# A change to a kernel

A Trainium2 kernel in raw Bass. Each change is traced through the code before it is run; then its result is given, and at the end why.

## The inputs

The reference program's inputs, by name, type and shape:

~~~text
r_x_dense: float32 [512, 13]
r_x_sparse: int32 [512, 26]
L0_rec_emb_tables: float32 [26, 12500, 32]
L0_rec_lin_tables: float32 [26, 12500]
L0_rec_W0: float32 [845, 1024]
L0_rec_b0: float32 [1024]
L0_rec_W1: float32 [1024, 512]
L0_rec_b1: float32 [512]
L0_rec_W2: float32 [512, 256]
L0_rec_b2: float32 [256]
L0_rec_Wout: float32 [256, 1]
L0_rec_bout: float32 [1]
~~~

## The kernel

This version passes the check below.

~~~python
from contextlib import ExitStack
import concourse.bass as bass
from concourse import mybir
ALU = mybir.AluOpType
ACT = mybir.ActivationFunctionType
AX = mybir.AxisListType
F32 = mybir.dt.float32
I32 = mybir.dt.int32
P = 128
BLOCK = 32
BANK = 512
QUADS = 6
SLICES = QUADS + 1
TAIL_SLICE = QUADS
ORDER = [TAIL_SLICE] + list(range(QUADS))
GROUPS = [range(0, 4), range(4, 8), range(8, 12)]
TAILS = range(12, 16)
QUARTERS = P // BLOCK
def pair_column(group, pair):
    before = sum(len(g) // 2 * (2 * QUADS + 1) for g in GROUPS[:group])
    return before + pair - GROUPS[group][0] // 2
def quad_column(group, quad, block):
    blocks = GROUPS[group]
    return pair_column(group, blocks[0] // 2) + len(blocks) // 2 + quad * len(blocks) + block - blocks[0]
def tail_column(quad, block):
    first = sum(len(g) // 2 * (2 * QUADS + 1) for g in GROUPS)
    return first + len(TAILS) // 2 + (block - TAILS[0]) * QUADS + quad
def deepfm(nc, table, slots, w0, w1, w2, dense_t, columns, tail_bias, tail_out, out):
    rows, ROW = table.shape
    D = ROW - 1
    BATCH = out.shape[0]
    EXTRA = dense_t.shape[0]
    IN, H1 = w0.shape
    H2, H3 = w2.shape
    PAIR = P // 2
    TAIL = PAIR + EXTRA
    FEATURES = (IN - EXTRA) // D
    VOCAB = rows // FEATURES
    BLOCKS = BATCH // BLOCK
    PAIRS = BLOCKS // 2
    GATHERS = slots.shape[2]
    FIRST = pair_column(1, GROUPS[1][0] // 2)
    M1, M2, M3 = H1 // P, H2 // P, H3 // P
    assert D == BLOCK and QUADS * P + TAIL == IN and H3 == 2 * P
    B1, B2 = 0, M2
    WOUT = B2 + M3
    BOUT = WOUT + M3
    SEL = BOUT + 1
    COLUMNS = columns.shape[1]
    with ExitStack() as ctx:
        def sb(name, shape, dt=F32):
            return ctx.enter_context(nc.sbuf_tensor(name, shape, dt))
        def ps(name, shape):
            return ctx.enter_context(nc.psum_tensor(name, shape, F32))
        def sem(name):
            return ctx.enter_context(nc.semaphore(name))
        slot = sb("slot", [P, 2, GATHERS], I32)
        wrap = sb("wrap", [P, GATHERS])
        wrapped = sb("wrapped", [P, GATHERS])
        low = sb("low", [P, GATHERS])
        row_id = sb("row_id", [P, GATHERS], I32)
        quad_rows = sb("quad_rows", [P, QUADS, BLOCKS, ROW])
        pair_rows = sb("pair_rows", [P, PAIRS, ROW])
        x_t = sb("x_t", [P, SLICES, BATCH])
        w0_sb = sb("w0_sb", [P, SLICES, H1])
        w1_sb = sb("w1_sb", [P, M1, H2])
        w2_sb = sb("w2_sb", [P, M2, H3])
        col = sb("col", [P, COLUMNS])
        weight = sb("weight", [P, 3])
        warm = sb("warm", [1, 1])
        h1 = sb("h1", [P, M1, BATCH])
        h2 = sb("h2", [P, M2, BATCH])
        h3 = sb("h3", [P, M3, BATCH])
        quad_squares = sb("quad_squares", [P, BLOCKS, QUADS, D])
        pair_squares = sb("pair_squares", [P, PAIRS, D])
        quad_sq = sb("quad_sq", [P, BLOCKS])
        pair_sq = sb("pair_sq", [P, PAIRS])
        quad_lin = sb("quad_lin", [P, BLOCKS])
        part = sb("part", [P, BLOCKS])
        pair_part = sb("pair_part", [P, PAIRS])
        wide = sb("wide", [P, BATCH])
        emb_sum = sb("emb_sum", [P, BATCH])
        bias_row = sb("bias_row", [P, H2 + H3])
        first_one = sb("first_one", [P, BLOCK])
        out_weight = sb("out_weight", [P, H3 // QUARTERS])
        r1 = sb("r1", [P, len(TAILS), H1 // QUARTERS])
        r2 = sb("r2", [P, len(TAILS), H2 // QUARTERS])
        h1_t = sb("h1_t", [P, len(TAILS), M1, BLOCK])
        h2_t = sb("h2_t", [P, len(TAILS), M2, BLOCK])
        r3 = sb("r3", [P, len(TAILS), H3 // QUARTERS])
        dnn = sb("dnn", [P, len(TAILS)])
        s_sq = sb("s_sq", [P, BATCH])
        probs = sb("probs", [1, BATCH])
        ps1 = ps("ps1", [P, M1 // 2, 2, BANK // 2])
        ps2 = ps("ps2", [P, M2 // 2, 2, BANK // 2])
        ps3 = ps("ps3", [P, M3, BANK // 2])
        ps_row = ps("ps_row", [P, BANK])
        slot_loaded = [sem(f"slot_loaded{n}") for n in range(2)]
        col_loaded = sem("col_loaded")
        dense_loaded = sem("dense_loaded")
        w0_loaded = [sem(f"w0_loaded{k}") for k in range(SLICES)]
        w1_loaded = [sem(f"w1_loaded{k}") for k in range(2)]
        w2_loaded = sem("w2_loaded")
        warm_set = sem("warm_set")
        weight_set = sem("weight_set")
        id_step = sem("id_step")
        ids_ready = sem("ids_ready")
        gathered = [[sem(f"gathered{g}_{k}") for k in range(SLICES)] for g in range(len(GROUPS))]
        x_ready = sem("x_ready")
        l0_done = sem("l0_done")
        h1_ready = sem("h1_ready")
        l1_done = sem("l1_done")
        h2_ready = sem("h2_ready")
        l2_done = sem("l2_done")
        h3_ready = sem("h3_ready")
        squares_ready = sem("squares_ready")
        emb_step = sem("emb_step")
        emb_sum_ready = sem("emb_sum_ready")
        lin_ready = sem("lin_ready")
        part_ready = sem("part_ready")
        pair_part_ready = sem("pair_part_ready")
        part_full = sem("part_full")
        wide_ready = sem("wide_ready")
        s_done = sem("s_done")
        s_sq_ready = sem("s_sq_ready")
        logit_done = sem("logit_done")
        probs_ready = sem("probs_ready")
        stored = sem("stored")
        zeroed = sem("zeroed")
        one_set = sem("one_set")
        tail_bias_loaded = sem("tail_bias_loaded")
        tail_out_loaded = sem("tail_out_loaded")
        tail_pairs = sem("tail_pairs")
        tail_gathered = [[sem(f"tail_gathered{b}_{q}") for q in range(QUADS)] for b in TAILS]
        tail_x_ready = [sem(f"tail_x_ready{b}") for b in TAILS]
        tail_l0_done = sem("tail_l0_done")
        r1_ready = sem("r1_ready")
        h1_t_ready = sem("h1_t_ready")
        tail_l1_done = sem("tail_l1_done")
        r2_ready = sem("r2_ready")
        h2_t_ready = sem("h2_t_ready")
        tail_l2_done = sem("tail_l2_done")
        dnn_ready = sem("dnn_ready")
        tail_emb_step = sem("tail_emb_step")
        tail_emb_ready = sem("tail_emb_ready")
        tail_squares = sem("tail_squares")
        tail_lin = sem("tail_lin")
        tail_pair_part = sem("tail_pair_part")
        tail_part = sem("tail_part")
        tail_part_full = sem("tail_part_full")
        tail_s_done = sem("tail_s_done")
        tail_s_sq = sem("tail_s_sq")
        tail_logit = sem("tail_logit")
        tail_probs = sem("tail_probs")
        tail_l0 = [ps1[:, n, 0, :] for n in range(2)]
        tail_l1 = [ps1[:, 2 + n, 0, 0:H2 // QUARTERS] for n in range(2)]
        tail_l2 = [ps2[:, n, 0, 0:H3 // QUARTERS] for n in range(2)]
        tail_s = ps3[0:BLOCK, 0, 0:D]
        tail_row = ps_row[0:1, 0:BLOCK]
        tail_cols = [slice(b * BLOCK, (b + 1) * BLOCK) for b in TAILS]
        def cols(group):
            blocks = GROUPS[group]
            return slice(blocks[0] * BLOCK, (blocks[-1] + 1) * BLOCK)
        block = ctx.enter_context(nc.Block())
        @block.sync
        def _(sp):
            for n, some in enumerate((slice(0, FIRST), slice(FIRST, GATHERS))):
                sp.dma_start(slot[:, :, some], slots[:, :, some]).then_inc(slot_loaded[n], 16)
            sp.dma_start(x_t[PAIR:TAIL, TAIL_SLICE, :], dense_t).then_inc(dense_loaded, 16)
            sp.dma_start(w0_sb[0:TAIL, TAIL_SLICE, :], w0[QUADS * P:IN, :]).then_inc(w0_loaded[TAIL_SLICE], 16)
            sp.dma_start(col[:], columns).then_inc(col_loaded, 16)
            for k in range(QUADS):
                sp.dma_start(w0_sb[:, k, :], w0[k * P:k * P + P, :]).then_inc(w0_loaded[k], 16)
            w1_rows = w1.rearrange("(m p) n -> p m n", p=P)
            half = M1 // 2
            for n in range(2):
                sp.dma_start(w1_sb[:, n * half:(n + 1) * half, :], w1_rows[:, n * half:(n + 1) * half, :]
                             ).then_inc(w1_loaded[n], 16)
            sp.dma_start(w2_sb[:], w2.rearrange("(m p) n -> p m n", p=P)).then_inc(w2_loaded, 16)
            sp.dma_start(out_weight[:], tail_out).then_inc(tail_out_loaded, 16)
            sp.wait_ge(zeroed, 3)
            sp.dma_start(bias_row[0:1, :], tail_bias).then_inc(tail_bias_loaded, 16)
            whole = out.rearrange("(a b) -> a b", a=1)
            grouped = TAILS[0] * BLOCK
            sp.wait_ge(probs_ready, len(GROUPS))
            sp.dma_start(whole[:, 0:grouped], probs[:, 0:grouped]).then_inc(stored, 16)
            sp.wait_ge(tail_probs, len(TAILS))
            sp.dma_start(whole[:, grouped:], probs[:, grouped:]).then_inc(stored, 16)
            sp.wait_ge(stored, 32)
        @block.gpsimd
        def _(pool):
            def gather(done, dst, at):
                pool.indirect_dma_start(
                    out=dst, out_offset=None, in_=table,
                    in_offset=bass.IndirectOffsetOnAxis(ap=row_id[:, at:at + 1], axis=0),
                ).then_inc(done, 16)
            for g, blocks in enumerate(GROUPS):
                if g < 2:
                    pool.wait_ge(ids_ready, g + 1)
                for pair in range(blocks[0] // 2, blocks[-1] // 2 + 1):
                    gather(gathered[g][TAIL_SLICE], pair_rows[:, pair, :], pair_column(g, pair))
                for q in range(QUADS):
                    for b in blocks:
                        gather(gathered[g][q], quad_rows[:, q, b, :], quad_column(g, q, b))
            for pair in range(TAILS[0] // 2, PAIRS):
                gather(tail_pairs, pair_rows[:, pair, :], tail_column(0, TAILS[0]) - PAIRS + pair)
            for n, b in enumerate(TAILS):
                for q in range(QUADS):
                    gather(tail_gathered[n][q], quad_rows[:, q, b, :], tail_column(q, b))
        @block.vector
        def _(dve):
            nc.vector.memset(warm[:], 0.0).then_inc(warm_set, 1)
            nc.vector.memset(weight[:, 0:1], 1.0).then_inc(weight_set, 1)
            nc.vector.memset(weight[:, 1:2], 0.5 * BLOCK / P).then_inc(weight_set, 1)
            nc.vector.memset(weight[:, 2:3], 0.5).then_inc(weight_set, 1)
            def row_ids(piece, some):
                raw, row0 = slot[:, 0, some], slot[:, 1, some]
                dve.wait_ge(slot_loaded[piece], 16)
                nc.vector.tensor_scalar(wrap[:, some], raw, 0.0, float(VOCAB), ALU.is_lt, ALU.mult
                                        ).then_inc(id_step, 1)
                nc.vector.scalar_tensor_tensor(low[:, some], raw, float(VOCAB - 1), row0, ALU.min, ALU.add
                                               ).then_inc(id_step, 1)
                dve.wait_ge(id_step, 3 * piece + 2)
                nc.vector.tensor_tensor(wrapped[:, some], wrap[:, some], low[:, some], ALU.add
                                        ).then_inc(id_step, 1)
                dve.wait_ge(id_step, 3 * piece + 3)
                nc.vector.tensor_tensor(row_id[:, some], wrapped[:, some], row0, ALU.max).then_inc(ids_ready, 1)
            def turn_slice(g, k):
                blocks = GROUPS[g]
                if k == TAIL_SLICE:
                    dve.wait_ge(gathered[g][k], len(blocks) // 2 * 16)
                    both = x_t[0:PAIR, k, cols(g)].rearrange("p (n h b) -> p n h b", h=2, b=BLOCK)
                    pairs = slice(blocks[0] // 2, blocks[-1] // 2 + 1)
                    nc.vector.transpose(both[:, :, 0, :], pair_rows[0:PAIR, pairs, 0:D])
                    nc.vector.transpose(both[:, :, 1, :], pair_rows[PAIR:P, pairs, 0:D]).then_inc(x_ready, 1)
                else:
                    dve.wait_ge(gathered[g][k], len(blocks) * 16)
                    nc.vector.transpose(x_t[:, k, cols(g)].rearrange("p (n b) -> p n b", b=BLOCK),
                                        quad_rows[:, k, blocks[0]:blocks[-1] + 1, 0:D]).then_inc(x_ready, 1)
            def sum_group(g):
                blocks = GROUPS[g]
                some = slice(blocks[0], blocks[-1] + 1)
                pairs = slice(blocks[0] // 2, blocks[-1] // 2 + 1)
                dve.wait_ge(x_ready, (g + 1) * SLICES)
                nc.vector.tensor_reduce(emb_sum[:, cols(g)], x_t[:, 0:QUADS, cols(g)].rearrange("p q b -> p b q"),
                                        AX.X, ALU.add).then_inc(emb_step, 1)
                nc.vector.tensor_reduce(quad_lin[:, some], quad_rows[:, :, some, D].rearrange("p q n -> p n q"),
                                        AX.X, ALU.add).then_inc(lin_ready, 1)
                dve.wait_ge(emb_step, g + 1)
                nc.vector.tensor_tensor(emb_sum[0:PAIR, cols(g)], emb_sum[0:PAIR, cols(g)],
                                        x_t[0:PAIR, TAIL_SLICE, cols(g)], ALU.add).then_inc(emb_sum_ready, 1)
                dve.wait_ge(lin_ready, g + 1)
                dve.wait_ge(squares_ready, g + 1)
                nc.vector.scalar_tensor_tensor(part[:, some], quad_sq[:, some], -0.5, quad_lin[:, some],
                                               ALU.mult, ALU.add).then_inc(part_ready, 1)
                nc.vector.scalar_tensor_tensor(pair_part[:, pairs], pair_sq[:, pairs], -0.5, pair_rows[:, pairs, D],
                                               ALU.mult, ALU.add).then_inc(pair_part_ready, 1)
                dve.wait_ge(part_ready, g + 1)
                dve.wait_ge(pair_part_ready, g + 1)
                by_half = part[:, some].rearrange("p (n h) -> p n h", h=2)
                for h in range(2):
                    rows_ = slice(h * PAIR, (h + 1) * PAIR)
                    nc.vector.tensor_tensor(by_half[rows_, :, h], by_half[rows_, :, h], pair_part[rows_, pairs],
                                            ALU.add).then_inc(part_full, 1)
                dve.wait_ge(part_full, 2 * (g + 1))
                nc.vector.tensor_tensor(wide[:, cols(g)].rearrange("p (n b) -> p n b", b=BLOCK),
                                        part[:, some].unsqueeze(2).to_broadcast([P, len(blocks), BLOCK]),
                                        col[:, SEL:SEL + len(blocks) * BLOCK].rearrange("p (n b) -> p n b", b=BLOCK),
                                        ALU.mult).then_inc(wide_ready, 1)
            row_ids(0, slice(0, FIRST))
            row_ids(1, slice(FIRST, GATHERS))
            nc.vector.memset(bias_row[:], 0.0).then_inc(zeroed, 1)
            nc.vector.memset(first_one[:], 0.0).then_inc(zeroed, 1)
            nc.vector.memset(s_sq[:, TAILS[0] * BLOCK:], 0.0).then_inc(zeroed, 1)
            dve.wait_ge(zeroed, 3)
            nc.vector.memset(first_one[0:1, :], 1.0).then_inc(one_set, 1)
            dve.wait_ge(col_loaded, 16)
            for g in range(len(GROUPS)):
                for k in ORDER:
                    turn_slice(g, k)
                sum_group(g)
            def turn_tail(n, quads):
                for q in quads:
                    dve.wait_ge(tail_gathered[n][q], 16)
                    nc.vector.transpose(x_t[:, q, tail_cols[n]], quad_rows[:, q, TAILS[n], 0:D]
                                        ).then_inc(tail_x_ready[n], 1)
            def sum_tail(n):
                b, half, pair = TAILS[n], n % 2, TAILS[n] // 2
                rows_ = slice(half * PAIR, (half + 1) * PAIR)
                dve.wait_ge(tail_x_ready[n], SLICES)
                nc.vector.tensor_reduce(emb_sum[:, tail_cols[n]],
                                        x_t[:, 0:QUADS, tail_cols[n]].rearrange("p q b -> p b q"),
                                        AX.X, ALU.add).then_inc(tail_emb_step, 1)
                nc.vector.tensor_reduce(quad_lin[:, b:b + 1], quad_rows[:, :, b:b + 1, D].rearrange("p q n -> p n q"),
                                        AX.X, ALU.add).then_inc(tail_lin, 1)
                dve.wait_ge(tail_emb_step, n + 1)
                nc.vector.tensor_tensor(emb_sum[0:PAIR, tail_cols[n]], emb_sum[0:PAIR, tail_cols[n]],
                                        x_t[0:PAIR, TAIL_SLICE, tail_cols[n]], ALU.add).then_inc(tail_emb_ready, 1)
                dve.wait_ge(tail_lin, n + 1)
                dve.wait_ge(tail_squares, n + 1)
                nc.vector.scalar_tensor_tensor(part[:, b:b + 1], quad_sq[:, b:b + 1], -0.5, quad_lin[:, b:b + 1],
                                               ALU.mult, ALU.add).then_inc(tail_part, 1)
                if half == 0:
                    nc.vector.scalar_tensor_tensor(pair_part[:, pair:pair + 1], pair_sq[:, pair:pair + 1], -0.5,
                                                   pair_rows[:, pair, D:D + 1], ALU.mult, ALU.add
                                                   ).then_inc(tail_pair_part, 1)
                dve.wait_ge(tail_part, n + 1)
                dve.wait_ge(tail_pair_part, n // 2 + 1)
                nc.vector.tensor_tensor(part[rows_, b:b + 1], part[rows_, b:b + 1], pair_part[rows_, pair:pair + 1],
                                        ALU.add).then_inc(tail_part_full, 1)
            dve.wait_ge(tail_pairs, len(TAILS) // 2 * 16)
            for n, b in enumerate(TAILS):
                h = n % 2
                nc.vector.transpose(x_t[0:PAIR, TAIL_SLICE, tail_cols[n]],
                                    pair_rows[h * PAIR:(h + 1) * PAIR, b // 2, 0:D]).then_inc(tail_x_ready[n], 1)
            turn_tail(0, range(QUADS))
            dve.wait_ge(tail_out_loaded, 16)
            for n in range(len(TAILS)):
                more = n + 1 < len(TAILS)
                if more:
                    turn_tail(n + 1, [0])
                for part_ in range(2):
                    dve.wait_ge(r1_ready, 2 * n + part_ + 1)
                    nc.vector.transpose(h1_t[:, n, part_ * M1 // 2:(part_ + 1) * M1 // 2, :],
                                        r1[:, n, part_ * P:(part_ + 1) * P].rearrange("p (c i) -> p c i", i=BLOCK)
                                        ).then_inc(h1_t_ready, 1)
                if more:
                    turn_tail(n + 1, [1, 2])
                sum_tail(n)
                dve.wait_ge(r2_ready, n + 1)
                nc.vector.transpose(h2_t[:, n], r2[:, n, :].rearrange("p (c i) -> p c i", i=BLOCK)
                                    ).then_inc(h2_t_ready, 1)
                if more:
                    turn_tail(n + 1, [3])
                dve.wait_ge(tail_l2_done, n + 1)
                nc.vector.scalar_tensor_tensor(r3[:, n, :], tail_l2[n % 2], 0.0, out_weight[:], ALU.max, ALU.mult,
                                               accum_out=dnn[:, n:n + 1]).then_inc(dnn_ready, 1)
                if more:
                    turn_tail(n + 1, [4, 5])
        @block.tensor
        def _(pe):
            def layer(ps_, w, m, k, rhs, start, stop):
                return nc.tensor.matmul(ps_, w[0:rhs.shape[0], k, m * P:m * P + P], rhs,
                                        start=start, stop=stop, skip_group_check=True)
            def multiply_group(g):
                width = len(GROUPS[g]) * BLOCK
                l0_out = [ps1[:, m // 2, m % 2, 0:width] for m in range(M1)]
                l1_out = [ps2[:, m // 2, m % 2, 0:width] for m in range(M2)]
                l2_out = [ps3[:, m, 0:width] for m in range(M3)]
                emb_sum_out = ps1[:, 0, 1, P:P + width]
                logit_row = ps_row[0:1, 0:width]
                for i, k in enumerate(ORDER):
                    if g == 0:
                        pe.wait_ge(w0_loaded[k], 16)
                    pe.wait_ge(x_ready, g * SLICES + i + 1)
                    n = TAIL if k == TAIL_SLICE else P
                    for m in range(M1):
                        mm = layer(l0_out[m], w0_sb, m, k, x_t[0:n, k, cols(g)],
                                   start=(i == 0 and m % 2 == 0), stop=(i == SLICES - 1))
                        if i == SLICES - 1 and m % 2 == 1:
                            mm.then_inc(l0_done, 1)
                early = M1 // 2
                for k in range(early):
                    if g == 0 and k == 0:
                        pe.wait_ge(w1_loaded[0], 16)
                    if k % 2 == 0:
                        pe.wait_ge(h1_ready, g * (M1 // 2) + k // 2 + 1)
                    for m in range(M2):
                        layer(l1_out[m], w1_sb, m, k, h1[:, k, cols(g)],
                              start=(k == 0 and m % 2 == 0), stop=False)
                if g == 0:
                    pe.wait_ge(w1_loaded[1], 16)
                for m in range(M2):
                    for k in range(early, M1):
                        if m == 0 and k % 2 == 0:
                            pe.wait_ge(h1_ready, g * (M1 // 2) + k // 2 + 1)
                        mm = layer(l1_out[m], w1_sb, m, k, h1[:, k, cols(g)],
                                   start=False, stop=(k == M1 - 1))
                    mm.then_inc(l1_done, 1)
                pe.wait_ge(emb_sum_ready, g + 1)
                nc.tensor.matmul(emb_sum_out, col[:, SEL:SEL + P], emb_sum[:, cols(g)],
                                 start=True, stop=True).then_inc(s_done, 1)
                if g == 0:
                    pe.wait_ge(w2_loaded, 16)
                for k in range(M2):
                    pe.wait_ge(h2_ready, g * M2 + k + 1)
                    for m in range(M3):
                        mm = layer(l2_out[m], w2_sb, m, k, h2[:, k, cols(g)],
                                   start=(k == 0 and m == 0), stop=(k == M2 - 1))
                mm.then_inc(l2_done, 1)
                pe.wait_ge(wide_ready, g + 1)
                nc.tensor.matmul(logit_row, weight[:, 0:1], wide[:, cols(g)], start=True, stop=False,
                                 skip_group_check=True)
                pe.wait_ge(s_sq_ready, g + 1)
                nc.tensor.matmul(logit_row, weight[:, 1:2], s_sq[:, cols(g)], start=False, stop=False,
                                 skip_group_check=True)
                for k in range(M3):
                    pe.wait_ge(h3_ready, g * M3 + k + 1)
                    mm = nc.tensor.matmul(logit_row, col[:, WOUT + k:WOUT + k + 1], h3[:, k, cols(g)],
                                          start=False, stop=(k == M3 - 1), skip_group_check=True)
                mm.then_inc(logit_done, 1)
            pe.wait_ge(dense_loaded, 16)
            pe.wait_ge(col_loaded, 16)
            pe.wait_ge(weight_set, 3)
            for g in range(len(GROUPS)):
                multiply_group(g)
            def quarter(weights, j):
                return weights.rearrange("p (c j i) -> p j c i", j=QUARTERS, i=BLOCK)[:, j]
            def in_quarter(ps_, j):
                return ps_[j * BLOCK:(j + 1) * BLOCK, :].rearrange("p (c i) -> p c i", i=BLOCK)
            def tail_l0_slices(n, places):
                for i in places:
                    k = ORDER[i]
                    rows_ = TAIL if k == TAIL_SLICE else P
                    pe.wait_ge(tail_x_ready[n], i + 1)
                    for j in range(QUARTERS):
                        mm = nc.tensor.matmul(in_quarter(tail_l0[n % 2], j), x_t[0:rows_, k, tail_cols[n]],
                                              quarter(w0_sb[0:rows_, k, :], j), start=(i == 0), stop=(i == SLICES - 1),
                                              skip_group_check=True)
                    if i == SLICES - 1:
                        mm.then_inc(tail_l0_done, 1)
            def tail_l1_all(n):
                for j in range(QUARTERS):
                    nc.tensor.matmul(in_quarter(tail_l1[n % 2], j), first_one[:], quarter(bias_row[:, 0:H2], j),
                                     start=True, stop=False, skip_group_check=True)
                for c in range(M1):
                    if c % (M1 // 2) == 0:
                        pe.wait_ge(h1_t_ready, 2 * n + c // (M1 // 2) + 1)
                    for j in range(QUARTERS):
                        mm = nc.tensor.matmul(in_quarter(tail_l1[n % 2], j), h1_t[:, n, c, :],
                                              quarter(w1_sb[:, c, :], j), start=False, stop=(c == M1 - 1),
                                              skip_group_check=True)
                mm.then_inc(tail_l1_done, 1)
            def tail_l2_all(n):
                for j in range(QUARTERS):
                    nc.tensor.matmul(in_quarter(tail_l2[n % 2], j), first_one[:], quarter(bias_row[:, H2:], j),
                                     start=True, stop=False, skip_group_check=True)
                pe.wait_ge(h2_t_ready, n + 1)
                for c in range(M2):
                    for j in range(QUARTERS):
                        mm = nc.tensor.matmul(in_quarter(tail_l2[n % 2], j), h2_t[:, n, c, :],
                                              quarter(w2_sb[:, c, :], j), start=False, stop=(c == M2 - 1),
                                              skip_group_check=True)
                mm.then_inc(tail_l2_done, 1)
            def tail_sum(n):
                pe.wait_ge(tail_emb_ready, n + 1)
                nc.tensor.matmul(tail_s, col[:, SEL:SEL + BLOCK], emb_sum[:, tail_cols[n]], start=True, stop=True
                                 ).then_inc(tail_s_done, 1)
            def tail_logits(n):
                if n == 0:
                    pe.wait_ge(probs_ready, len(GROUPS))
                else:
                    pe.wait_ge(tail_probs, n)
                pe.wait_ge(tail_part_full, n + 1)
                nc.tensor.matmul(tail_row, part[:, TAILS[n]:TAILS[n] + 1], col[:, SEL:SEL + BLOCK],
                                 start=True, stop=False, skip_group_check=True)
                pe.wait_ge(tail_s_sq, n + 1)
                nc.tensor.matmul(tail_row, weight[:, 2:3], s_sq[:, tail_cols[n]], start=False, stop=False,
                                 skip_group_check=True)
                pe.wait_ge(dnn_ready, n + 1)
                nc.tensor.matmul(tail_row, dnn[:, n:n + 1], col[:, SEL:SEL + BLOCK],
                                 start=False, stop=True, skip_group_check=True).then_inc(tail_logit, 1)
            pe.wait_ge(one_set, 1)
            pe.wait_ge(tail_bias_loaded, 16)
            tail_l0_slices(0, range(SLICES))
            for n in range(len(TAILS)):
                more = n + 1 < len(TAILS)
                if more:
                    tail_l0_slices(n + 1, [0, 1])
                tail_l1_all(n)
                if more:
                    tail_l0_slices(n + 1, [2, 3])
                tail_sum(n)
                tail_l2_all(n)
                if more:
                    tail_l0_slices(n + 1, [4])
                tail_logits(n)
                if more:
                    tail_l0_slices(n + 1, [5, 6])
        @block.scalar
        def _(act):
            def square_group(g):
                blocks = GROUPS[g]
                for pair in range(blocks[0] // 2, blocks[-1] // 2 + 1):
                    nc.scalar.activation(pair_squares[:, pair, :], pair_rows[:, pair, 0:D], ACT.Square,
                                         accum_out=pair_sq[:, pair:pair + 1])
                for b in blocks:
                    done = nc.scalar.activation(quad_squares[:, b], quad_rows[:, :, b, 0:D], ACT.Square,
                                                accum_out=quad_sq[:, b:b + 1])
                done.then_inc(squares_ready, 1)
            def activate_group(g):
                width = len(GROUPS[g]) * BLOCK
                for m in range(M1 // 2):
                    act.wait_ge(l0_done, g * (M1 // 2) + m + 1)
                    nc.scalar.activation(h1[:, 2 * m:2 * m + 2, cols(g)], ps1[:, m, :, 0:width], ACT.Relu
                                         ).then_inc(h1_ready, 1)
                act.wait_ge(x_ready, (g + 1) * SLICES)
                square_group(g)
                for m in range(M2):
                    act.wait_ge(l1_done, g * M2 + m // 2 * 2 + 2)
                    nc.scalar.activation(h2[:, m, cols(g)], ps2[:, m // 2, m % 2, 0:width], ACT.Relu,
                                         bias=col[:, B1 + m:B1 + m + 1]).then_inc(h2_ready, 1)
                act.wait_ge(s_done, g + 1)
                nc.scalar.activation(s_sq[:, cols(g)], ps1[:, 0, 1, P:P + width], ACT.Square).then_inc(s_sq_ready, 1)
                act.wait_ge(l2_done, g + 1)
                for m in range(M3):
                    nc.scalar.activation(h3[:, m, cols(g)], ps3[:, m, 0:width], ACT.Relu,
                                         bias=col[:, B2 + m:B2 + m + 1]).then_inc(h3_ready, 1)
                act.wait_ge(logit_done, g + 1)
                nc.scalar.activation(probs[:, cols(g)], ps_row[0:1, 0:width], ACT.Sigmoid,
                                     bias=col[0:1, BOUT:BOUT + 1]).then_inc(probs_ready, 1)
            act.wait_ge(warm_set, 1)
            nc.scalar.activation(warm[:], warm[:], ACT.Sigmoid)
            act.wait_ge(col_loaded, 16)
            for g in range(len(GROUPS)):
                activate_group(g)
            for n, b in enumerate(TAILS):
                act.wait_ge(tail_l0_done, n + 1)
                for part_ in range(2):
                    half = slice(part_ * P, (part_ + 1) * P)
                    nc.scalar.activation(r1[:, n, half], tail_l0[n % 2][:, half], ACT.Relu).then_inc(r1_ready, 1)
                act.wait_ge(tail_x_ready[n], SLICES)
                if n % 2 == 0:
                    nc.scalar.activation(pair_squares[:, b // 2, :], pair_rows[:, b // 2, 0:D], ACT.Square,
                                         accum_out=pair_sq[:, b // 2:b // 2 + 1])
                nc.scalar.activation(quad_squares[:, b], quad_rows[:, :, b, 0:D], ACT.Square,
                                     accum_out=quad_sq[:, b:b + 1]).then_inc(tail_squares, 1)
                act.wait_ge(tail_l1_done, n + 1)
                nc.scalar.activation(r2[:, n, :], tail_l1[n % 2], ACT.Relu).then_inc(r2_ready, 1)
                act.wait_ge(zeroed, 3)
                act.wait_ge(tail_s_done, n + 1)
                nc.scalar.activation(s_sq[0:BLOCK, tail_cols[n]], tail_s, ACT.Square).then_inc(tail_s_sq, 1)
                act.wait_ge(tail_logit, n + 1)
                nc.scalar.activation(probs[:, tail_cols[n]], tail_row, ACT.Sigmoid,
                                     bias=col[0:1, BOUT:BOUT + 1]).then_inc(tail_probs, 1)
def kernel(r_x_dense, r_x_sparse, L0_rec_emb_tables, L0_rec_lin_tables, L0_rec_W0, L0_rec_b0,
           L0_rec_W1, L0_rec_b1, L0_rec_W2, L0_rec_b2, L0_rec_Wout, L0_rec_bout):
    import numpy as np
    import concourse.bacc as bacc
    from concourse.bass_utils import run_bass_kernel_spmd
    emb, lin = np.asarray(L0_rec_emb_tables), np.asarray(L0_rec_lin_tables)
    features, vocab, d = emb.shape
    batch = r_x_sparse.shape[0]
    per_quad = P // BLOCK
    blocks = batch // BLOCK
    table = np.concatenate([emb, lin[:, :, None]], axis=2).reshape(features * vocab, d + 1)
    def by_gather(x):
        x = x.reshape(blocks, BLOCK, features).transpose(0, 2, 1)
        columns = []
        for group in GROUPS:
            for pair in range(group[0] // 2, group[-1] // 2 + 1):
                columns.append(x[2 * pair:2 * pair + 2, QUADS * per_quad:, :].reshape(P))
            for q in range(QUADS):
                for b in group:
                    columns.append(x[b, q * per_quad:(q + 1) * per_quad, :].reshape(P))
        for pair in range(TAILS[0] // 2, blocks // 2):
            columns.append(x[2 * pair:2 * pair + 2, QUADS * per_quad:, :].reshape(P))
        for b in TAILS:
            for q in range(QUADS):
                columns.append(x[b, q * per_quad:(q + 1) * per_quad, :].reshape(P))
        return np.stack(columns, axis=1)
    first_row = np.broadcast_to(np.arange(0, features * vocab, vocab, dtype=np.int32), (batch, features))
    slots = np.stack([by_gather(np.asarray(r_x_sparse)), by_gather(first_row)], axis=1)
    def in_columns(v):
        return np.asarray(v).reshape(-1, P).T
    bout = np.broadcast_to(np.asarray(L0_rec_bout).reshape(1, 1), (P, 1))
    sel = np.tile(np.eye(BLOCK, dtype=np.float32), (per_quad, per_quad))
    columns = np.concatenate([in_columns(L0_rec_b1), in_columns(L0_rec_b2), in_columns(L0_rec_Wout), bout, sel], axis=1)
    dense = np.asarray(r_x_dense)
    arrays = {
        "table": table, "slots": slots,
        "w0": np.concatenate([np.asarray(L0_rec_W0), np.asarray(L0_rec_b0)[None, :]], axis=0),
        "w1": np.asarray(L0_rec_W1), "w2": np.asarray(L0_rec_W2),
        "dense_t": np.concatenate([dense.T, np.ones((1, batch), dense.dtype)], axis=0), "columns": columns,
        "tail_bias": np.concatenate([np.asarray(L0_rec_b1), np.asarray(L0_rec_b2)])[None, :],
        "tail_out": np.repeat(np.asarray(L0_rec_Wout).reshape(-1, per_quad, BLOCK).transpose(1, 0, 2).reshape(per_quad, -1),
                              BLOCK, axis=0),
    }
    arrays = {k: np.ascontiguousarray(a) for k, a in arrays.items()}
    nc = bacc.Bacc("TRN2", target_bir_lowering=False, num_devices=1)
    args = [nc.dram_tensor(k, a.shape, mybir.dt.from_np(a.dtype), kind="ExternalInput").ap()
            for k, a in arrays.items()]
    out = nc.dram_tensor("out", (batch,), F32, kind="ExternalOutput").ap()
    deepfm(nc, *args, out)
    r = run_bass_kernel_spmd(nc, [arrays], core_ids=[0])
    return r.results[0]["out"]
~~~

## The check

Each version is built for the chip and then run in the instruction-level simulator with its race detector on. The run must end, and the outputs must be finite and agree with the reference within bounds. A version can fail by a data race, a semaphore race, a deadlock, NaN or inf, wrong values, a read of memory that it has not written, or a refusal by the build. The simulator fills memory that was never written with NaN and refuses most reads of bytes that still belong to an earlier tile.

## Change 1, to the kernel above

~~~diff
--- before.py
+++ after.py
@@ -13,8 +13,8 @@
 SLICES = QUADS + 1
 TAIL_SLICE = QUADS
 ORDER = [TAIL_SLICE] + list(range(QUADS))
-GROUPS = [range(0, 4), range(4, 8), range(8, 12)]
-TAILS = range(12, 16)
+GROUPS = [range(0, 4), range(4, 8)]
+TAILS = range(8, 16)
 QUARTERS = P // BLOCK
 def pair_column(group, pair):
     before = sum(len(g) // 2 * (2 * QUADS + 1) for g in GROUPS[:group])
@@ -22,9 +22,11 @@
 def quad_column(group, quad, block):
     blocks = GROUPS[group]
     return pair_column(group, blocks[0] // 2) + len(blocks) // 2 + quad * len(blocks) + block - blocks[0]
+def tail_pair_column(pair):
+    first = sum(len(g) // 2 * (2 * QUADS + 1) for g in GROUPS)
+    return first + (pair - TAILS[0] // 2) * (2 * QUADS + 1)
 def tail_column(quad, block):
-    first = sum(len(g) // 2 * (2 * QUADS + 1) for g in GROUPS)
-    return first + len(TAILS) // 2 + (block - TAILS[0]) * QUADS + quad
+    return tail_pair_column(block // 2) + 1 + block % 2 * QUADS + quad
 def deepfm(nc, table, slots, w0, w1, w2, dense_t, columns, tail_bias, tail_out, out):
     rows, ROW = table.shape
     D = ROW - 1
@@ -130,7 +132,7 @@
         one_set = sem("one_set")
         tail_bias_loaded = sem("tail_bias_loaded")
         tail_out_loaded = sem("tail_out_loaded")
-        tail_pairs = sem("tail_pairs")
+        tail_pairs = [sem(f"tail_pairs{n}") for n in range(len(TAILS) // 2)]
         tail_gathered = [[sem(f"tail_gathered{b}_{q}") for q in range(QUADS)] for b in TAILS]
         tail_x_ready = [sem(f"tail_x_ready{b}") for b in TAILS]
         tail_l0_done = sem("tail_l0_done")
@@ -152,7 +154,7 @@
         tail_s_sq = sem("tail_s_sq")
         tail_logit = sem("tail_logit")
         tail_probs = sem("tail_probs")
-        tail_l0 = [ps1[:, n, 0, :] for n in range(2)]
+        tail_l0 = [ps1[:, half, 0, 0:P] for half in range(2)]
         tail_l1 = [ps1[:, 2 + n, 0, 0:H2 // QUARTERS] for n in range(2)]
         tail_l2 = [ps2[:, n, 0, 0:H3 // QUARTERS] for n in range(2)]
         tail_s = ps3[0:BLOCK, 0, 0:D]
@@ -181,11 +183,12 @@
             sp.wait_ge(zeroed, 3)
             sp.dma_start(bias_row[0:1, :], tail_bias).then_inc(tail_bias_loaded, 16)
             whole = out.rearrange("(a b) -> a b", a=1)
-            grouped = TAILS[0] * BLOCK
+            last = TAILS[-1] * BLOCK
             sp.wait_ge(probs_ready, len(GROUPS))
-            sp.dma_start(whole[:, 0:grouped], probs[:, 0:grouped]).then_inc(stored, 16)
+            sp.wait_ge(tail_probs, len(TAILS) - 1)
+            sp.dma_start(whole[:, 0:last], probs[:, 0:last]).then_inc(stored, 16)
             sp.wait_ge(tail_probs, len(TAILS))
-            sp.dma_start(whole[:, grouped:], probs[:, grouped:]).then_inc(stored, 16)
+            sp.dma_start(whole[:, last:], probs[:, last:]).then_inc(stored, 16)
             sp.wait_ge(stored, 32)
         @block.gpsimd
         def _(pool):
@@ -202,9 +205,9 @@
                 for q in range(QUADS):
                     for b in blocks:
                         gather(gathered[g][q], quad_rows[:, q, b, :], quad_column(g, q, b))
-            for pair in range(TAILS[0] // 2, PAIRS):
-                gather(tail_pairs, pair_rows[:, pair, :], tail_column(0, TAILS[0]) - PAIRS + pair)
             for n, b in enumerate(TAILS):
+                if n % 2 == 0:
+                    gather(tail_pairs[n // 2], pair_rows[:, b // 2, :], tail_pair_column(b // 2))
                 for q in range(QUADS):
                     gather(tail_gathered[n][q], quad_rows[:, q, b, :], tail_column(q, b))
         @block.vector
@@ -308,35 +311,39 @@
                 dve.wait_ge(tail_pair_part, n // 2 + 1)
                 nc.vector.tensor_tensor(part[rows_, b:b + 1], part[rows_, b:b + 1], pair_part[rows_, pair:pair + 1],
                                         ALU.add).then_inc(tail_part_full, 1)
-            dve.wait_ge(tail_pairs, len(TAILS) // 2 * 16)
-            for n, b in enumerate(TAILS):
-                h = n % 2
-                nc.vector.transpose(x_t[0:PAIR, TAIL_SLICE, tail_cols[n]],
-                                    pair_rows[h * PAIR:(h + 1) * PAIR, b // 2, 0:D]).then_inc(tail_x_ready[n], 1)
+            def turn_pair(n):
+                dve.wait_ge(tail_pairs[n // 2], 16)
+                for h in range(2):
+                    nc.vector.transpose(x_t[0:PAIR, TAIL_SLICE, tail_cols[n + h]],
+                                        pair_rows[h * PAIR:(h + 1) * PAIR, TAILS[n] // 2, 0:D]
+                                        ).then_inc(tail_x_ready[n + h], 1)
+            turn_pair(0)
             turn_tail(0, range(QUADS))
             dve.wait_ge(tail_out_loaded, 16)
             for n in range(len(TAILS)):
                 more = n + 1 < len(TAILS)
-                if more:
-                    turn_tail(n + 1, [0])
                 for part_ in range(2):
                     dve.wait_ge(r1_ready, 2 * n + part_ + 1)
                     nc.vector.transpose(h1_t[:, n, part_ * M1 // 2:(part_ + 1) * M1 // 2, :],
                                         r1[:, n, part_ * P:(part_ + 1) * P].rearrange("p (c i) -> p c i", i=BLOCK)
                                         ).then_inc(h1_t_ready, 1)
                 if more:
-                    turn_tail(n + 1, [1, 2])
+                    if (n + 1) % 2 == 0:
+                        turn_pair(n + 1)
+                    turn_tail(n + 1, [0])
                 sum_tail(n)
+                if more:
+                    turn_tail(n + 1, [1])
                 dve.wait_ge(r2_ready, n + 1)
                 nc.vector.transpose(h2_t[:, n], r2[:, n, :].rearrange("p (c i) -> p c i", i=BLOCK)
                                     ).then_inc(h2_t_ready, 1)
                 if more:
-                    turn_tail(n + 1, [3])
+                    turn_tail(n + 1, [2])
                 dve.wait_ge(tail_l2_done, n + 1)
                 nc.vector.scalar_tensor_tensor(r3[:, n, :], tail_l2[n % 2], 0.0, out_weight[:], ALU.max, ALU.mult,
                                                accum_out=dnn[:, n:n + 1]).then_inc(dnn_ready, 1)
                 if more:
-                    turn_tail(n + 1, [4, 5])
+                    turn_tail(n + 1, [3, 4, 5])
         @block.tensor
         def _(pe):
             def layer(ps_, w, m, k, rhs, start, stop):
@@ -413,12 +420,14 @@
                     k = ORDER[i]
                     rows_ = TAIL if k == TAIL_SLICE else P
                     pe.wait_ge(tail_x_ready[n], i + 1)
-                    for j in range(QUARTERS):
-                        mm = nc.tensor.matmul(in_quarter(tail_l0[n % 2], j), x_t[0:rows_, k, tail_cols[n]],
-                                              quarter(w0_sb[0:rows_, k, :], j), start=(i == 0), stop=(i == SLICES - 1),
-                                              skip_group_check=True)
-                    if i == SLICES - 1:
-                        mm.then_inc(tail_l0_done, 1)
+                    for half in range(2):
+                        some = slice(half * M1 // 2, (half + 1) * M1 // 2)
+                        for j in range(QUARTERS):
+                            mm = nc.tensor.matmul(in_quarter(tail_l0[half], j), x_t[0:rows_, k, tail_cols[n]],
+                                                  quarter(w0_sb[0:rows_, k, :], j)[:, some],
+                                                  start=(i == 0), stop=(i == SLICES - 1), skip_group_check=True)
+                        if i == SLICES - 1:
+                            mm.then_inc(tail_l0_done, 1)
             def tail_l1_all(n):
                 for j in range(QUARTERS):
                     nc.tensor.matmul(in_quarter(tail_l1[n % 2], j), first_one[:], quarter(bias_row[:, 0:H2], j),
@@ -465,18 +474,16 @@
             tail_l0_slices(0, range(SLICES))
             for n in range(len(TAILS)):
                 more = n + 1 < len(TAILS)
-                if more:
-                    tail_l0_slices(n + 1, [0, 1])
                 tail_l1_all(n)
                 if more:
-                    tail_l0_slices(n + 1, [2, 3])
+                    tail_l0_slices(n + 1, [0, 1, 2])
                 tail_sum(n)
                 tail_l2_all(n)
                 if more:
-                    tail_l0_slices(n + 1, [4])
+                    tail_l0_slices(n + 1, [3])
                 tail_logits(n)
                 if more:
-                    tail_l0_slices(n + 1, [5, 6])
+                    tail_l0_slices(n + 1, [4, 5, 6])
         @block.scalar
         def _(act):
             def square_group(g):
@@ -515,10 +522,10 @@
             for g in range(len(GROUPS)):
                 activate_group(g)
             for n, b in enumerate(TAILS):
-                act.wait_ge(tail_l0_done, n + 1)
                 for part_ in range(2):
+                    act.wait_ge(tail_l0_done, 2 * n + part_ + 1)
                     half = slice(part_ * P, (part_ + 1) * P)
-                    nc.scalar.activation(r1[:, n, half], tail_l0[n % 2][:, half], ACT.Relu).then_inc(r1_ready, 1)
+                    nc.scalar.activation(r1[:, n, half], tail_l0[part_], ACT.Relu).then_inc(r1_ready, 1)
                 act.wait_ge(tail_x_ready[n], SLICES)
                 if n % 2 == 0:
                     nc.scalar.activation(pair_squares[:, b // 2, :], pair_rows[:, b // 2, 0:D], ACT.Square,
@@ -553,9 +560,9 @@
             for q in range(QUADS):
                 for b in group:
                     columns.append(x[b, q * per_quad:(q + 1) * per_quad, :].reshape(P))
-        for pair in range(TAILS[0] // 2, blocks // 2):
-            columns.append(x[2 * pair:2 * pair + 2, QUADS * per_quad:, :].reshape(P))
         for b in TAILS:
+            if b % 2 == 0:
+                columns.append(x[b:b + 2, QUADS * per_quad:, :].reshape(P))
             for q in range(QUADS):
                 columns.append(x[b, q * per_quad:(q + 1) * per_quad, :].reshape(P))
         return np.stack(columns, axis=1)
~~~

### Trace

1. The hunks in order.
- `GROUPS` drops to two groups and `TAILS` becomes `range(8, 16)`. This changes every `len(GROUPS)` and `len(TAILS)` size and count.
- `tail_pair_column` is new and `tail_column` is renumbered. Both index `row_id`.
- `tail_pairs` becomes four semaphores.
- `tail_l0` is now indexed by half: `ps1` banks 0 and 1, 128 columns each.
- The sync engine's stores split at column 480.
- Pool interleaves each pair gather with its quads.
- DVE gets `turn_pair`, and the `turn_tail` calls move.
- PE splits L0 by half, with two `tail_l0_done` increments per tail, and its L0 places move.
- ACT waits for each half.
- The host column order changes.

2. Dimensions. The old `tail_l0` had 256 columns, so H1/4 = 256, H1 = 1024 and M1 = 8. `out_weight` and the PSUM budget fit H2 = 512 and H3 = 256. The banks are then `ps1` 4, `ps2` 2, `ps3` 1 and `ps_row` 1, eight in all, unchanged.

3. Columns. Does each gather read its own ids? A group holds 2 * 13 = 26 columns, so the tails start at 52.
- Pair 4 is at 52. Block 8 is at 53..58 and block 9 (`block % 2 * QUADS` = 6) at 59..64. Pair 5 is at 65.
- The last is pair 7 at 91, with block 15 at 98..103.
- The host appends, for b = 8, one pair column and six quads, then six quads for b = 9. The positions are identical, and the total of 104 equals GATHERS.
- FIRST = 26. Group 1 waits for `ids_ready` 2, which covers columns 26..103, and the tails follow on the same Pool queue.

4. Space. Taking the inferred sizes, bytes per partition:
- inputs, ids and rows: 832 + 1664 + 12672 + 1056 = 16224
- `x_t` and weights: 14336 + 28672 + 16384 + 4096 = 63488
- `col`, `weight`, `warm`: 564
- `h1`, `h2`, `h3`: 28672
- squares: 13312, and small statistics: 256
- `wide`, `emb_sum`: 4096
- bias, one, out weight: 3456
- `r1`, `r2`, `h1_t`, `h2_t`, `r3`, `dnn`: 8192 + 4096 + 8192 + 4096 + 2048 + 32 = 26656
- `s_sq`, `probs`: 4096

The sum is 160820 bytes, about 157 KiB. The Trainium skill's SBUF page leaves about 208 KiB usable.

5. Semaphores. 61 are outside the changed lists. `gathered` has 14, `tail_gathered` 48, `tail_x_ready` 8 and `tail_pairs` 4, so 135 in all against the 256 on the core, of which some are reserved. The earlier total was 111. They likely fit.

6. Shapes of the split L0. `quarter(...)[:, some]` takes c from 0:4 or 4:8 of `[rows, 8, 32]`. `half * M1 // 2` gives 0 and 4, and `(half + 1) * M1 // 2` gives 4 and 8. The output `in_quarter(tail_l0[half], j)` is 32 partitions by (4, 32). Both sides have 128 columns. Feature c*128 + j*32 + i lands in r1 column c*32 + i, as `r1[:, n, half]` and the unchanged `h1_t` transposes expect.

7. Accumulation. Each (half, j) has its own bank and quadrant, and `start=(i == 0)` opens it once per tail. Can another start clear its bits between places? `tail_l1` is in `ps1` banks 2 and 3, `tail_l2` in `ps2`, `tail_s` in `ps3`, and the row in `ps_row`. None lies in `ps1` banks 0 or 1, so an open L0(n+1) keeps its bits across `tail_sum(n)`, `tail_l2_all(n)` and `tail_logits(n)`.

8. The main suspicion: L0 is no longer double buffered by n. Can L0(n+1) overwrite what ACT still reads?
- L0(n+1) place 0 now follows `tail_l1_all(n)`, whose last wait is `h1_t_ready` >= 2n + 2.
- DVE gives that after waiting for `r1_ready` 2n + 2, which ACT sets when its second read of `tail_l0` completes.
- For n = 0 the wait is 2, for n = 3 it is 8, and for n = 6 it is 14. Removing the old earlier `[0, 1]` places is what makes one copy enough.
- Tail 0 itself writes banks 0 and 1 after `multiply_group(1)`. That waited for `h1_ready` up to 8 and for `s_sq_ready` 2, covering ACT's reads of both.

9. Half signals. Half 0's increment is on its last matmul (j = 3), and the tensor engine page says matmuls complete in program order, so 2n + 1 covers all four quarters. ACT then reads bank 0 while PE writes bank 1. Different banks do not collide. 2n + 2 opens bank 1, and there are 16 increments in all for n up to 7.

10. Other PSUM reuse with eight tails.
- `tail_l1[n % 2]` was last read for n - 2. `h2_t_ready` n - 1 was waited for in `tail_l2_all(n - 2)`.
- `tail_l2[n % 2]` was last read by DVE for n - 2, covered by `dnn_ready` in `tail_logits(n - 2)`.
- `tail_s` is covered by `tail_s_sq` n in the preceding logits, and `tail_row` by `tail_probs` n.
- At n = 0 the group's `h1_ready`, `h2_ready`, `h3_ready` and `probs_ready` waits serve.

11. Do the slice counts match the places?
- For tail 0, `turn_pair(0)` gives 1 and quads 0..5 bring it to 7.
- For n = 0, `tail_x_ready[1]` already holds 1. DVE adds quad 0, sums tail 0, then adds quad 1, making 3. PE places 0..2 need 3.
- Quad 2 makes 4 for place 3. Quads 3, 4, 5 make 7 for places 4..6.
- For n = 1, `turn_pair(2)` comes first and increments lists 2 and 3. n = 3 and n = 5 repeat this, and no n + 1 exceeds 7.

12. Deadlock over one trip n.
- DVE `sum_tail(n)` needs `tail_squares` n + 1. ACT reaches that after r1(n) and `tail_x_ready[n]` 7, both already available.
- PE, stalled at place 2, has already issued L1(n), so ACT can produce r2(n) and DVE h2_t(n).
- PE then needs quad 1, which DVE issues before waiting for `r2_ready`. Place 3 needs quad 2, issued before DVE waits for `tail_l2_done`, and L2 is earlier on PE.
- Logits need `dnn_ready` n + 1, issued before quads 3..5.
- ACT's waits for `tail_s_done` and `tail_logit` come from PE work that needs nothing ACT signals after that wait: the logits need `tail_s_sq` n + 1, which ACT gives before it waits for `tail_logit`. At n = 7 `more` is false and all chains end. No cycle appears.

13. Gathered data. Each `tail_pairs[n // 2]` receives one gather and is waited for at the full 16. ACT's reads of `pair_rows` and `quad_rows` follow `tail_x_ready[n]` 7, issued by DVE after its gather waits. DVE's read of `pair_rows` column D at even n follows its own `turn_pair`. `pair_part` is written for all 128 partitions at even n, and the odd n waits for n // 2 + 1.

14. Initialised memory. `s_sq` is cleared from column 256. PE's `one_set` wait sits behind DVE's `zeroed` wait, and ACT waits for `zeroed` too. The groups write `s_sq` columns 0..255 only, so the ranges are disjoint. `x_t` rows 64 up to TAIL come from `dense_loaded`, waited for by PE.

15. Stores. Columns 0..479 wait for `probs_ready` 2 and `tail_probs` 7, covering tails 0..6 (block 14 ends at 480). Columns 480..511 wait for 8. ACT's concurrent write to 480..511 does not overlap the first store, and `stored` is only waited for at 32.

16. Weighing. No fault was found. The riskiest access is L0(n+1) writing `ps1` banks 0 and 1 with a single copy; `pe.wait_ge(h1_t_ready, 2 * n + c // (M1 // 2) + 1)`, reached with 2n + 2 before it, closes it. The forecast is that the version passes.

Verdict before the run: it passes the check (chance of passing: 93 in 100).

### Result

The version passed the check. It also gave the right result on a Trainium2 chip.

## Why change 1 passed

A near version failed with a data race:

~~~text
PsumBankConflict: PSUM bank conflict (core 0): Activation READ(ps1) and the earlier PE WRITE(ps1) both use PSUM bank 0, partitions 0-31, and nothing orders them: the earlier instruction is PE instruction #231 and engine Activation is only synchronized with PE instructions through #230.
Prior Instruction I-1036 :  PE Matmult out=[dt.float32@ps1_set+128:[[2048, 32], [1, 128]]] in=[dt.float32@w0_sb_set+5632:[[7168, 128], [128, 4], [1, 32]], dt.float32@x_t_set+2816:[[3584, 128], [1, 32]]] start_tensor_calc=False stop_tensor_calc=True tile_size=(128, 32) tile_position=(0, 0) 
[cut]
~~~

From that version to this one:

~~~diff
--- before.py
+++ after.py
@@ -155,5 +155,5 @@
         tail_logit = sem("tail_logit")
         tail_probs = sem("tail_probs")
-        tail_l0 = [ps1[:, n, 0, :] for n in range(2)]
+        tail_l0 = [ps1[:, half, 0, 0:P] for half in range(2)]
         tail_l1 = [ps1[:, 2 + n, 0, 0:H2 // QUARTERS] for n in range(2)]
         tail_l2 = [ps2[:, n, 0, 0:H3 // QUARTERS] for n in range(2)]
@@ -421,17 +421,12 @@
                     rows_ = TAIL if k == TAIL_SLICE else P
                     pe.wait_ge(tail_x_ready[n], i + 1)
-                    if i < SLICES - 1:
-                        for j in range(QUARTERS):
-                            nc.tensor.matmul(in_quarter(tail_l0[n % 2], j), x_t[0:rows_, k, tail_cols[n]],
-                                             quarter(w0_sb[0:rows_, k, :], j), start=(i == 0), stop=False,
-                                             skip_group_check=True)
-                        continue
                     for half in range(2):
                         some = slice(half * M1 // 2, (half + 1) * M1 // 2)
                         for j in range(QUARTERS):
-                            mm = nc.tensor.matmul(in_quarter(tail_l0[n % 2], j)[:, some], x_t[0:rows_, k, tail_cols[n]],
-                                                  quarter(w0_sb[0:rows_, k, :], j)[:, some], start=False, stop=True,
-                                                  skip_group_check=True)
-                        mm.then_inc(tail_l0_done, 1)
+                            mm = nc.tensor.matmul(in_quarter(tail_l0[half], j), x_t[0:rows_, k, tail_cols[n]],
+                                                  quarter(w0_sb[0:rows_, k, :], j)[:, some],
+                                                  start=(i == 0), stop=(i == SLICES - 1), skip_group_check=True)
+                        if i == SLICES - 1:
+                            mm.then_inc(tail_l0_done, 1)
             def tail_l1_all(n):
                 for j in range(QUARTERS):
@@ -531,5 +526,5 @@
                     act.wait_ge(tail_l0_done, 2 * n + part_ + 1)
                     half = slice(part_ * P, (part_ + 1) * P)
-                    nc.scalar.activation(r1[:, n, half], tail_l0[n % 2][:, half], ACT.Relu).then_inc(r1_ready, 1)
+                    nc.scalar.activation(r1[:, n, half], tail_l0[part_], ACT.Relu).then_inc(r1_ready, 1)
                 act.wait_ge(tail_x_ready[n], SLICES)
                 if n % 2 == 0:
~~~

The easiest place to break is the half-by-half handoff of L0. ACT starts on half 0 at `act.wait_ge(tail_l0_done, 2 * n + part_ + 1)` while PE still issues half 1. What keeps it right is `tail_l0 = [ps1[:, half, 0, 0:P] for half in range(2)]`: half 0 lies in `ps1` bank 0, half 1 in bank 1.

The near version kept both halves of a tail in the bank of `tail_l0[n % 2]`. The message shows it. PE #231 writes `ps1_set+128`, the second half's first column, on partitions 0-31, with `stop_tensor_calc=True`. Its `w0_sb_set+5632` is 5 * 1024 + 512 (k = 5, c = 4), and `x_t_set+2816` is 5 * 512 + 256 (tail 0). ACT, synchronized through #230, reads bank 0. The conflict is by bank and quadrant; the columns are disjoint. The message and the Trainium skill's PSUM page both give that rule.

With one copy per half, L0(n+1) must not start before ACT has read L0(n). `tail_l1_all(n)` comes first on PE and waits for `h1_t_ready` 2n + 2, which DVE gives only after `r1_ready` 2n + 2.

The trace in hindsight. The forecast was right. Step 9 decided it: "ACT then reads bank 0 while PE writes bank 1", the very point on which the near version failed. Step 8 closes the other risk, reuse of a single copy, with waits of 2, 8 and 14 at n = 0, 3 and 6. Step 16 ranks that reuse as riskiest; the near run shows the half handoff as the one actually hit. Recounted: 104 gather columns, 135 semaphores against 111, 160820 bytes. Steps 2 and 4 rest on inferred H2 = 512 and H3 = 256; H1 = 1024 follows from the 256 columns and fits the 7168 stride in the message. The pass settles deadlock and column order in the simulator; the separate chip run gave the right result too.

To carry over. When one PSUM result is split so that a reader starts on the first part while TensorE still writes the rest, check that the parts lie in different banks or quadrants, since disjoint columns of one bank and quadrant still collide. If this uses up the double buffering, find the wait that puts the next tile's first write after the last read.
